# A change to a kernel

A Trainium2 kernel in raw Bass. Each change is traced through the code before it is run; then its result is given, and at the end why.

## The inputs

From the reference program:

~~~python
kernel_name = 'mk_lm_tower_d2_tok_ids512_r4_80dea3'
~~~

The reference program's inputs, by name, type and shape:

~~~text
x: int32 [1, 2048]
L0_tok_weights: float32 [64, 128]
L0_attn_Wq: float32 [128, 128]
L0_attn_bq: float32 [128]
L0_attn_Wk: float32 [128, 128]
L0_attn_bk: float32 [128]
L0_attn_Wv: float32 [128, 128]
L0_attn_bv: float32 [128]
L0_attn_Wo: float32 [128, 128]
L0_attn_bo: float32 [128]
L0_attn_gamma: float32 [128]
L0_attn_beta: float32 [128]
L0_ffn_w_gate: float32 [64, 128]
L0_ffn_w1: float32 [64, 64, 128]
L0_ffn_w2: float32 [64, 64, 128]
L0_ffn_w3: float32 [64, 64, 128]
L0_ffn_w_sg: float32 [256, 128]
L0_ffn_w_su: float32 [256, 128]
L0_ffn_w_sd: float32 [128, 256]
L1_attn_ln_w: float32 [128]
L1_attn_ln_b: float32 [128]
L1_attn_in_proj_w: float32 [1536, 128]
L1_attn_conv_w: float32 [768, 3]
L1_attn_conv_b: float32 [768]
L1_attn_x_proj_w: float32 [24, 768]
L1_attn_dt_head_w: float32 [768, 8]
L1_attn_dt_head_b: float32 [768]
L1_attn_D_param: float32 [768]
L1_attn_reduce_w: float32 [128, 768]
L1_attn_wq: float32 [128, 128]
L1_attn_wk: float32 [128, 128]
L1_attn_wv: float32 [128, 128]
L1_attn_W1: float32 [8, 16, 16]
L1_attn_b1: float32 [8, 1, 16]
L1_attn_ttt_norm_w: float32 [8, 16]
L1_attn_ttt_norm_b: float32 [8, 16]
L1_attn_lr_w: float32 [8, 1, 128]
L1_attn_lr_b: float32 [8]
L1_attn_token_idx_delta: float32 [8]
L1_attn_post_norm_w: float32 [128]
L1_attn_post_norm_b: float32 [128]
L1_attn_qnet_w: float32 [128, 128]
L1_attn_gain_q_w: float32 [128, 128]
L1_attn_gain_k_w: float32 [128, 128]
L1_ffn_W_q: float32 [128, 1024]
L1_ffn_keys: float32 [8, 64, 2, 64]
L1_ffn_down_embed: float32 [16384, 128]
L1_ffn_up_embed: float32 [16384, 128]
~~~

## The kernel

This version passes the check below. Parts that the changes do not touch are left out, as marked.

~~~python
from contextlib import ExitStack
import numpy as np
import concourse.bass as bass
from concourse import mybir
F32 = mybir.dt.float32
BF16 = mybir.dt.bfloat16
I32 = mybir.dt.int32
ACT = mybir.ActivationFunctionType
ALU = mybir.AluOpType
AX_X = mybir.AxisListType.X
T = 2048
D = 128
VOCAB = 64
# ... lines 14 to 29 left out
    def sb(self, name, shape, dt=F32):
        return self.stack.enter_context(self.nc.sbuf_tensor(f"{self.tag}_{name}", shape, dt))
    def ps(self, name, shape, dt=F32):
        return self.stack.enter_context(self.nc.psum_tensor(f"{self.tag}_{name}_ps", shape, dt))
    def sem(self, name):
        self.sems.append(self.flags.enter_context(self.nc.semaphore(f"{self.tag}_{name}")))
        return self.sems[-1]
def clear_ended(engine):
    for scope in Scope.ended:
        for sem in scope.sems:
# ... lines 40 to 64 left out
def layer_norm(nc, tag, src, dst, ones_over_d, eps, gamma=None, beta=None, add_to=None):
    HALF = CH // 2
    with Scope(nc, tag) as s:
        centred = s.sb("centred", [D, NCH, CH])
        squared = s.sb("squared", [D, NCH, CH])
        std, rstd = s.sb("std", [D, CH]), s.sb("rstd", [D, CH])
        eps_col = s.sb("eps", [D, 1])
        spread = s.sb("spread", [D, NCH, D])
        mean_ps = s.ps("mean", [D, NCH, CH])
        var_ps = s.ps("var", [D, CH])
# ... lines 75 to 79 left out
        half = lambda k: slice(k * HALF, (k + 1) * HALF)
        pair = lambda k: slice(2 * k, 2 * k + 2)
# ... lines 82 to 147 left out
U = VOCAB
NP = CH
HEADS = 8
DH = D // HEADS
HT = T // HEADS
SPLIT = 6 * DH
MAXROWS = SPLIT + 2 * HEADS
ABSENT = -1e30
def norm_columns(nc, tag, src, dst, n, ones_over_d, eps, gamma=None, beta=None, add_to=None):
    with Scope(nc, tag) as s:
        centred, squared, std, rstd = (s.sb(x, [D, n]) for x in ("centred", "squared", "std", "rstd"))
        eps_col = s.sb("eps", [D, 1])
        mean_ps, var_ps = s.ps("mean", [D, CH]), s.ps("var", [D, CH])
        S = {x: s.sem(x) for x in "eps_set mean_ready centred_ready squared_ready var_ready std_ready rstd_ready scaled done".split()}
        with nc.Block() as block:
            @block.gpsimd
            def _(pool):
                clear_ended(pool)
                pool.memset(eps_col[:], eps).then_inc(S["eps_set"], 1)
            @block.tensor
            def _(pe):
                nc.tensor.matmul(mean_ps[:, 0:n], ones_over_d[:], src, start=True, stop=True).then_inc(S["mean_ready"], 1)
                pe.wait_ge(S["squared_ready"], 1)
                nc.tensor.matmul(var_ps[:, 0:n], ones_over_d[:], squared[:], start=True, stop=True).then_inc(S["var_ready"], 1)
            @block.scalar
            def _(act):
                act.wait_ge(S["centred_ready"], 1)
                nc.scalar.activation(squared[:], centred[:], ACT.Square).then_inc(S["squared_ready"], 1)
                act.wait_ge(S["eps_set"], 1)
                act.wait_ge(S["var_ready"], 1)
                nc.scalar.activation(std[:], var_ps[:, 0:n], ACT.Sqrt, bias=eps_col[:]).then_inc(S["std_ready"], 1)
            @block.vector
            def _(dve):
                dve.wait_ge(S["mean_ready"], 1)
                nc.vector.tensor_tensor(centred[:], src, mean_ps[:, 0:n], ALU.subtract).then_inc(S["centred_ready"], 1)
                dve.wait_ge(S["std_ready"], 1)
                nc.vector.reciprocal(rstd[:], std[:]).then_inc(S["rstd_ready"], 1)
                dve.wait_ge(S["rstd_ready"], 1)
                if gamma is None:
                    nc.vector.tensor_tensor(dst, centred[:], rstd[:], ALU.mult).then_inc(S["done"], 1)
                    return
                nc.vector.scalar_tensor_tensor(out=centred[:], in0=centred[:], scalar=gamma, in1=rstd[:],
                                               op0=ALU.mult, op1=ALU.mult).then_inc(S["scaled"], 1)
                dve.wait_ge(S["scaled"], 1)
                if add_to is None:
                    nc.vector.tensor_scalar(dst, centred[:], beta, None, ALU.add).then_inc(S["done"], 1)
                else:
                    wide = lambda x: x.rearrange("p (a b) -> p a b", b=U)
                    nc.vector.scalar_tensor_tensor(out=wide(dst), in0=wide(centred[:]), scalar=beta, in1=add_to,
                                                   op0=ALU.add, op1=ALU.add).then_inc(S["done"], 1)
def embed(nc, ids, table_t, words, onehot, first, beside):
    with Scope(nc, "emb") as s:
# ... lines 200 to 202 left out
        loaded, words_loaded, vocab_set, cast, done = (s.sem(n) for n in ("loaded", "words_loaded", "vocab_set", "cast", "done"))
        with nc.Block() as block:
# ... lines 205 to 214 left out
            def _(pool):
                clear_ended(pool)
                for b in range(2):
                    pool.iota(vocab_i[b * U:(b + 1) * U, :], pattern=[[0, 1]], base=0, channel_multiplier=1).then_inc(vocab_set, 1)
            @block.vector
            def _(dve):
                dve.wait_ge(vocab_set, 2)
                nc.vector.tensor_copy(vocab_f[:], vocab_i[:]).then_inc(cast, 1)
                dve.wait_ge(cast, 1)
                dve.wait_ge(loaded, 16)
# ... lines 225 to 244 stand in the diff
        count, absent = s.sb("count", [D, HEADS]), s.sb("absent", [D, HEADS])
        absent_diag = s.sb("absent_diag", [U, HEADS, U])
        q_all = s.sb("q_all", [D, NP], BF16)
        k_all = s.sb("k_all", [D, HEADS, NP], BF16)
        t0, t1 = s.sb("t0", [D, 2, NP]), s.sb("t1", [D, 2, NP])
        part1, part2 = s.sb("part1", [D, 2, NP], BF16), s.sb("part2", [D, 2, NP], BF16)
        v_words = s.sb("v_words", [D, NB, DH])
        v_all = s.sb("v_all", [D, HEADS, NB, 4 * DH])
        word_max = s.sb("word_max", [D, NB, U])
        masked = s.sb("masked", [D, NB, HEADS, U])
        neg_max = s.sb("neg_max", [D, NB, HEADS])
        neg_parts = s.sb("neg_parts", [D, NB, HEADS, 2], BF16)
# ... lines 257 to 281 stand in the diff
                nc.gpsimd.tensor_copy(k_all[SPLIT:MAXROWS].rearrange("p h n -> p (h n)"),
                                      chooser_f[SPLIT:MAXROWS, :]).then_inc(S["chooser_ready"], 1)
            @block.tensor
            def _(pe):
                pe.wait_ge(loaded, ATT_LOADED)
                for a, w in enumerate((wk, wq)):
                    for c in range(HEADS):
                        mm = nc.tensor.matmul(proj_ps[:, a, c * U:(c + 1) * U], w[:, c * D:(c + 1) * D], xn2[:, 0:U],
# ... lines 290 to 303 left out
                for b in range(NB):
                    mm = nc.tensor.transpose(misc_ps[:].bitcast(BF16)[0:2 * HEADS, b * D:(b + 1) * D],
                                             neg_parts[:, b].rearrange("p h x -> p (h x)"), ident[:])
                mm.then_inc(S["turned"], 1)
                def scores(u):
                    pair, kb, x = u // (2 * NB), u // 2 % NB, u % 2
# ... lines 310 to 313 left out
                def values(u):
                    pair, kb, x = u // (2 * NB), u // 2 % NB, u % 2
                    pe.wait_ge(S["exp_done"], u + 1)
                    if kb == 0 and pair >= 2:
                        pe.wait_ge(S["ctx_ready"], 2 * (pair - 1))
                    nc.tensor.matmul(acc_ps[64 * x:64 * x + 64, pair % 2, :], v_all[:, 2 * pair + x, kb, :], probs[:, u % 4, :],
                                     start=(kb == 0), stop=(kb == NB - 1), skip_group_check=True).then_inc(S["pv_done"], 1)
                pe.wait_ge(S["word_max_ready"], NB)
# ... lines 322 to 329 stand in the diff
                    values(u)
                    values(u + 1)
# ... lines 332 to 342 stand in the diff
                    act.wait_ge(S["t0_ready"], a + 1)
                    nc.scalar.activation(part1[:, a, :], t0[:, a, :], ACT.Copy).then_inc(S["part1_ready"], 1)
                for a in range(2):
                    act.wait_ge(S["t1_ready"], a + 1)
                    nc.scalar.activation(part2[:, a, :], t1[:, a, :], ACT.Copy).then_inc(S["part2_ready"], 1)
# ... lines 348 to 351 left out
                nc.scalar.activation(q_all[SPLIT:MAXROWS, :], misc_ps[:].bitcast(BF16)[0:2 * HEADS, 0:NP],
                                     ACT.Copy).then_inc(S["rows_ready"], 1)
                act.wait_ge(S["absent_ready"], 1)
                for u in range(UNITS):
                    pair, x = u // (2 * NB), u % 2
                    act.wait_ge(S["st_ready"], u + 1)
                    if u >= 4:
# ... lines 359 to 364 stand in the diff
                V.reduce_sum(count[:], onehot[:].rearrange("p (h t) -> p h t", t=HT), AX_X).then_inc(S["counted"], 1)
                dve.wait_ge(S["counted"], 1)
                V.tensor_scalar(absent[:], count[:], 0.5, ABSENT, ALU.is_lt, ALU.mult).then_inc(S["absent_ready"], 1)
                dve.wait_ge(loaded, ATT_LOADED)
                dve.wait_ge(S["absent_ready"], 1)
                V.tensor_tensor(absent_diag[:], ident_f[0:U, 0:U].unsqueeze(1).broadcast_to([U, HEADS, U]),
                                absent[0:U, :].unsqueeze(2).broadcast_to([U, HEADS, U]), ALU.mult).then_inc(S["diag_ready"], 1)
# ... lines 372 to 391 left out
                    V.tensor_tensor(v_words[rows], heads(v_ps[rows, 0:D]), heads(bv[rows, :]), ALU.add).then_inc(S["v_words_ready"], 1)
# ... lines 393 to 401 left out
                V.tensor_reduce(neg_max[:].rearrange("p b h -> p (b h)"), masked[:].rearrange("p b h i -> p (b h) i"), AX_X, ALU.max,
# ... lines 403 to 405 left out
                dve.wait_ge(S["first_part"], 1)
                V.tensor_tensor(neg_parts[:, :, :, 1], neg_max[:], neg_parts[:, :, :, 0], ALU.subtract).then_inc(S["second_part"], 1)
# ... lines 408 to 429 stand in the diff
        total, nmean, var, rstd = (s.sb(x, [D, NCH]) for x in ("total", "nmean", "var", "rstd"))
        eps = s.sb("eps", [D, 1])
        turn_ps, tok_ps = s.ps("turn", [D, 2, CH]), s.ps("tok", [D, 6, CH])
        S = {n: s.sem(n) for n in ("cleared eps_set turn_ready words_ready total_ready nmean_ready centred_ready var_ready "
                                   "std_ready rstd_ready scaled_ready h_ready x_ready h_stored x_stored").split()}
        by_head = lambda ap: ap.rearrange("p (c x t) -> p c x t", x=2, t=HT)
        half = lambda ap, k: ap[:, 2 * k * D:(2 * k + 2) * D]
        pair = lambda ap, k: ap[:, 2 * k:2 * k + 2]
        wide = lambda ap, k: pair(ap, k).unsqueeze(2).broadcast_to([D, 2, D])
        by_tile = lambda ap: ap.rearrange("p (t d) -> p t d", d=D)
        cols = lambda c: slice(c * CH, (c + 1) * CH)
        bank = lambda x, c: tok_ps[:, c if x == 0 else (4 + c) % 6, :]
        with nc.Block() as block:
# ... lines 443 to 450 left out
            def _(pe):
                for k in range(2):
                    for t in range(2):
                        mm = nc.tensor.transpose(turn_ps[:, k, t * D:(t + 1) * D], src[:, (2 * k + t) * D:(2 * k + t + 1) * D],
# ... lines 455 to 461 left out
                for c in range(NCH):
                    pe.wait_ge(S["scaled_ready"], c // 2 + 1)
                    if c >= 2:
                        pe.wait_ge(S["h_stored"], c - 1)
                    nc.tensor.matmul(bank(1, c), scaled[:, c * D:(c + 1) * D], onehot[:, cols(c)], start=True,
                                     stop=True).then_inc(S["x_ready"], 1)
            @block.scalar
            def _(act):
# ... lines 470 to 478 stand in the diff
                                                 bias=nmean[:, t:t + 1], accum_out=var[:, t:t + 1])
                    x.then_inc(S["var_ready"], 1)
                    act.wait_ge(S["var_ready"], k + 1)
                    nc.scalar.activation(pair(rstd, k), pair(var, k), ACT.Sqrt, scale=(1.0 + EPS_2) / D,
                                         bias=eps[:]).then_inc(S["std_ready"], 1)
                for c in range(NCH):
                    act.wait_ge(S["x_ready"], c + 1)
                    nc.scalar.activation(xn[:, cols(c)], bank(1, c), ACT.Identity, scale=scale,
                                         bias=shift).then_inc(S["x_stored"], 1)
            @block.vector
# ... lines 489 to 494 stand in the diff
                    V.tensor_scalar(pair(nmean, k), pair(total, k), -1.0 / D, None, ALU.mult).then_inc(S["nmean_ready"], 1)
                    dve.wait_ge(S["nmean_ready"], k + 1)
                    V.tensor_tensor(by_tile(half(centred, k)), by_tile(half(words, k)), wide(nmean, k),
                                    ALU.add).then_inc(S["centred_ready"], 1)
                def scale_rows(k):
                    dve.wait_ge(S["std_ready"], k + 1)
                    V.reciprocal(pair(rstd, k), pair(rstd, k)).then_inc(S["rstd_ready"], 1)
# ... lines 502 to 504 left out
                def keep(c):
                    dve.wait_ge(S["h_ready"], c + 1)
                    V.tensor_copy(h[:, cols(c)], bank(0, c)).then_inc(S["h_stored"], 1)
# ... lines 508 to 514 left out
def lay_out_attention(inp):
# ... lines 516 to 520 left out
    masks = np.zeros((D, 4), np.float32)
# ... lines 522 to 525 left out
    chooser = np.zeros((HEADS, 2, HEADS, NP), np.float32)
    for h in range(HEADS):
        chooser[h, :, h] = 1.0
    return {
        "ids": a["x"].astype(np.int32).reshape(T),
        "table_t": np.ascontiguousarray(a["L0_tok_weights"].T),
# ... lines 532 to 540 stand in the diff
EXPERTS = 64
INTER = 64
PAIRS = EXPERTS // 2
TOP_K = 6
BIG = 3.0e38
TT = T // D
def router(nc, w_gate, row_masks, loaded, ident, xn, comb_a, comb_b):
    TT = NP // D
    with Scope(nc, "rt") as s:
# ... lines 550 to 556 left out
        total = s.sb("total", [D, TT])
# ... lines 558 to 562 left out
        S = {n: s.sem(n) for n in ("scores_ready stored top_ready cut left_ready shifted exp_ready "
                                   "chosen_ready masked total_ready inverse_ready weight_ready turned part_ready "
                                   "rest_ready a_ready rest2_ready b_ready").split()}
        wide = lambda ap: ap.broadcast_to([D, TT, EXPERTS])
        with nc.Block() as block:
# ... lines 568 to 571 left out
            def _(pe):
                pe.wait_ge(loaded, 32)
                for t in range(TT):
                    mm = nc.tensor.matmul(score_ps[:, t, :], xn[:, t * D:(t + 1) * D], w_gate[:],
# ... lines 576 to 591 left out
            def _(dve):
                dve.wait_ge(S["scores_ready"], 1)
                nc.vector.tensor_copy(score[:], score_ps[:]).then_inc(S["stored"], 1)
# ... lines 595 to 620 left out
                nc.vector.scalar_tensor_tensor(out=rest[:], in0=part[:], scalar=row_masks[:, 0:1],
                                               in1=comb_ps[:], op0=ALU.mult,
                                               op1=ALU.add).then_inc(S["rest_ready"], 1)
                dve.wait_ge(S["a_ready"], 1)
                nc.vector.tensor_tensor(rest2[:], rest[:], comb_a[:],
                                        ALU.subtract).then_inc(S["rest2_ready"], 1)
                dve.wait_ge(S["rest2_ready"], 1)
                nc.vector.tensor_scalar(comb_b[:], rest2[:], row_masks[:, 1:2], None,
                                        ALU.mult).then_inc(S["b_ready"], 1)
# ... lines 630 to 636 stand in the diff
        gate = s.sb("gate", [D, 2, NP])
        gated = s.sb("gated", [D, 2, NP])
        hidden = s.sb("hidden", [D, 2, NP])
        x1_ps, x3_ps, cb_ps = s.ps("x1", [D, 2, CH]), s.ps("x3", [D, 2, CH]), s.ps("cb", [D, 2, CH])
        out_ps = s.ps("out", [D, CH])
        S = {n: s.sem(n) for n in ("pick_ready x1_ready x3_ready cb_ready gate_ready gated_ready hidden_ready "
                                   "out_done stored").split()}
        with nc.Block() as block:
# ... lines 645 to 693 left out
            def _(dve):
                for n in range(ITEMS):
# ... lines 696 to 700 left out
                    if n < 2:
                        nc.vector.tensor_tensor(hidden[:, b, :], gate[:, b, :], x3_ps[:, b, :], ALU.mult).then_inc(S["gated_ready"], 1)
                        dve.wait_ge(S["gated_ready"], n + 1)
                        dve.sem_inc(S["hidden_ready"], 1)
                        continue
                    nc.vector.tensor_tensor(gated[:, b, :], gate[:, b, :], x3_ps[:, b, :], ALU.mult).then_inc(S["gated_ready"], 1)
                    dve.wait_ge(S["gated_ready"], n + 1)
# ... lines 708 to 714 stand in the diff
    routed = np.stack([w1.transpose(0, 2, 1), w3.transpose(0, 2, 1), w2], axis=2)
    sg, su, sd = a["L0_ffn_w_sg"], a["L0_ffn_w_su"], a["L0_ffn_w_sd"]
    shared = np.stack([np.stack([sg[i * D:(i + 1) * D].T, su[i * D:(i + 1) * D].T, sd[:, i * D:(i + 1) * D].T], 1)
                       for i in range(2)])
    packed = np.concatenate([shared, routed]).reshape((2 + PAIRS) * D, 3 * D)
    masks = np.zeros((D, 2), np.float32)
# ... lines 721 to 726 left out
PK_HEADS = 8
N_KEYS = 64
TOPK = 16
GROUPS = 2 * PK_HEADS
# ... lines 731 to 733 left out
CAND = sum(ROWS)
NSIM = GROUPS * N_KEYS
def product_key_weights(s):
    return {n: s.sb(f"pk_{n}", shape) for n, shape in dict(
        wq=[N_KEYS, GROUPS, D], keys=[N_KEYS, GROUPS, N_KEYS], up=[CAND, D], w=[D, NSIM + CAND]).items()}
def fetch_product_keys(sp, dram, k, loaded):
    flat = lambda ap: ap.rearrange("p a b -> p (a b)")
    for dst, src in ((flat(k["wq"][:]), "pk_wq"), (flat(k["keys"][:]), "pk_keys"), (k["up"][:], "pk_up"),
                     (k["w"][:, NSIM:], "pk_down")):
        sp.dma_start(dst, dram[src]).then_inc(loaded, 16)
def product_keys(nc, weights, ident, xn, h, out):
    with Scope(nc, "pk") as s:
# ... lines 746 to 749 left out
        for b in range(2):
            buf.append({n: s.sb(f"{n}{b}", shape) for n, shape in dict(
# ... lines 752 to 754 left out
                scaled=[D, PK_HEADS, CAND], quarter=[D, PK_HEADS // 2, CAND], pair=[D, PK_HEADS // 4, CAND],
# ... lines 756 to 758 left out
        out_ps = s.ps("out", [D, CH])
        S = {n: s.sem(n) for n in ("sims_ready xd_ready top_a cut_a top1_done "
                                   "cand_ready gelu_ready top_b cut_b top_c cut_c shifted exp_ready lowered others_ready masked "
                                   "total inverse scaled quartered paired wt_ready gwt_ready out_ready copied stored").split()}
        flat = lambda ap: ap.rearrange("p a b -> p (a b)")
        tile = lambda n: slice(n * D, n * D + D)
        with nc.Block() as block:
# ... lines 766 to 769 left out
                    sp.dma_start(out[tile(n), :], tokens[:, n, :]).then_inc(S["stored"], 16)
                sp.wait_ge(S["stored"], 16 * TT)
            @block.gpsimd
            def _(pool):
                clear_ended(pool)
                P = nc.gpsimd
# ... lines 776 to 815 left out
                    P.tensor_tensor(B["scaled"][:], B["masked"][:],
                                    B["inverse"][:].unsqueeze(2).broadcast_to([D, PK_HEADS, CAND]),
                                    ALU.mult).then_inc(S["scaled"], 1)
# ... lines 819 to 826 left out
                    P.tensor_tensor(B["pair"][:], B["quarter"][:, 0:PK_HEADS // 4, :], B["quarter"][:, PK_HEADS // 4:, :],
                                    ALU.add).then_inc(S["paired"], 1)
# ... lines 829 to 857 left out
                        mm = nc.tensor.matmul(wt_ps[:, 0:D], buf[n % 2]["pair"][:, g, :], ident[:], start=(g == 0),
                                              stop=(g == PK_HEADS // 4 - 1), skip_group_check=True)
# ... lines 860 to 974 left out
    wq = a["L1_ffn_W_q"].T.reshape(GROUPS, N_KEYS, D).transpose(1, 0, 2).reshape(N_KEYS, GROUPS * D)
# ... lines 976 to 979 left out
MB = 8
NMB = T // MB
RW = MB * HEADS
QUAD = 4
EXT = DH + 1
TTT_EPS = 1e-6
WIN = 5
GROUP = 3
BAND = D + 2 * WIN
# ... lines 989 to 1015 left out
        S = {x: s.sem(x) for x in (
            "norm_loaded gains_loaded lr_loaded pk_loaded projected cos_done sin_done rotated kv_done target_done "
            "ev_ready ev_stored lr_ready lr_stored eta_done eta_k_done edges sc_ready sc_masked mx_ready nmx_ready "
            "ex_ready inv_ready g_ready diag_ready out_ready stored pk_ready pk_stored consts padded prep prepared "
            "krow_ready set small_done").split()}
        cols = lambda c: slice(c * CH, (c + 1) * CH)
        order, at = [], {}
# ... lines 1023 to 1165 left out
                    mm = nc.tensor.matmul(pr[x // 8][:, x % 8 * N_KEYS:(x % 8 + 1) * N_KEYS], pk["wq"][:, x, :], pk["keys"][:, x, :],
                                          start=(x % 8 == 0), stop=(x % 8 == 7), skip_group_check=True)
# ... lines 1168 to 1296 left out
                    V.tensor_copy(gain[:, cols(c)], (pr[2], pr[3], pr[4], sc_ps)[c][:]).then_inc(S["stored"], 1)
# ... lines 1298 to 1304 left out
    for dst, src in ((k["head_cols"][:], "ttt_head_cols"), (k["head_rows"][:], "ttt_head_rows"),
                     (k["mask_ab"][:].rearrange("p a b c -> p (a b c)"), "ttt_mask_ab"),
                     (k["tok"][:, 0:MB], "ttt_inv"), (k["g"][:], "ttt_g"),
                     (k["w0"][:, 0:DH], "ttt_w0"), (k["b0"][RW:D, 0:DH], "ttt_b0")):
# ... lines 1309 to 1314 left out
        raw=[s.sb(f"raw{b}", [D, QUAD, 2, MB]) for b in range(2)],
# ... lines 1316 to 1323 left out
    for half, (src, off) in enumerate(((kT, MB), (qT, 0))):
# ... lines 1325 to 1327 left out
        P.tensor_copy(chain["raw"][b][:, :, half, :], x)
# ... lines 1329 to 1340 left out
        i_ = P.tensor_tensor(chain["up"][b][0:RW, j], kr[:, j, :].unsqueeze(1).broadcast_to([RW, HEADS, DH]),
                             constants["head_rows"][:].unsqueeze(2).broadcast_to([RW, HEADS, DH]), ALU.mult)
# ... lines 1343 to 1358 left out
        first, kq, raw, ab, up, bup, em, g2, z_part, grad = (chain[x] for x in (
            "first", "kq", "raw", "ab", "up", "bup", "em", "g2", "z_part", "grad"))
# ... lines 1361 to 1370 left out
        S = {n: s.sem(n) for n in (
            "kq_ready em_ready up_ready bup_ready gram_ready ab_ready z_ready z_stored var_done "
            "gz_done prod_done prod2_done r2_done root_done gzc_done zr_done factor_done cr_done w_done "
            "part_done grad_done state_ready zbar_ready w_stored zbar_stored").split()}
# ... lines 1375 to 1543 left out
        scaled = s.sb("scaled", [D, NCH, CH])
        var = s.sb("var", [D, NCH, CH // DH])
        eps = s.sb("eps", [D, 1])
        turn_ps = s.ps("turn", [D, NCH, CH])
# ... lines 1548 to 1660 left out
NT = 6
NS = 8
K3 = 3 * NS
XD = 96 + K3
# ... lines 1665 to 1812 left out
                def split(c):
                    cols = slice(c * CH, (c + 1) * CH)
                    dve.wait_ge(S["part1_ready"], c + 1)
                    nc.vector.scalar_tensor_tensor(out=rest[:, cols], in0=part1[:, cols], scalar=masks[:, 0:1],
                                                   in1=xd[:, cols], op0=ALU.mult, op1=ALU.add).then_inc(S["rest_ready"], 1)
# ... lines 1818 to 1846 left out
def longhorn_scan(nc, weights, loaded, ident, xn, xc, xd, xd_parts, picks, h_red, beside):
# ... lines 1848 to 1852 left out
    ST, QS = 3, 3
# ... lines 1854 to 2144 left out
def lay_out_lh(inp):
# ... lines 2146 to 2152 left out
    for j in range(3):
        for copy in range(3 if j else 1):
            at = 32 * j + NS * copy
# ... lines 2156 to 2164 left out
    masks = np.zeros((XD, 2), np.float32)
# ... lines 2166 to 2176 left out
    return {
# ... lines 2178 to 2185 left out
        "lh_spread": spread.reshape(D, NCH * XD),
        "gn_q": np.ascontiguousarray(a["L1_attn_gain_q_w"].T), "gn_k": np.ascontiguousarray(a["L1_attn_gain_k_w"].T),
        "gn_band": band, "qnet": np.ascontiguousarray(a["L1_attn_qnet_w"].T),
    }
def tower(nc, dram, out):
# ... lines 2191 to 2202 stand in the diff
            moe_w = [a.sb(f"moe_w{b}", [D, 3, D]) for b in range(WB)]
# ... lines 2204 to 2228 stand in the diff
            tp_loaded = a.sem("tp_loaded")
            constants, constants_loaded = chain_constants(a), a.sem("constants_loaded")
            def fetch_projections(sp):
                for dst, src in zip(tp_weights, ("ttt_wk", "ttt_wkp", "ttt_wq", "ttt_wqp", "ttt_wv")):
                    sp.dma_start(dst[:], dram[src]).then_inc(tp_loaded, 16)
                fetch_constants(sp, dram, constants, constants_loaded)
            with Scope(nc, "l1s") as b:
# ... lines 2236 to 2240 left out
                longhorn_inputs(nc, dram, xn, xc, xd, xd_parts, picks,
                                beside=lambda sp: fetch_longhorn(sp, dram, ls_weights, ls_loaded))
                longhorn_scan(nc, ls_weights, ls_loaded, ident, xn, xc, xd, xd_parts, picks, h_red, beside=fetch_projections)
            gain = a.sb("gain", [D, T])
            hidden = a.sb("hidden", [D, T])
            pk = product_key_weights(a)
            qnet, qnet_loaded = a.sb("qnet", [D, D]), a.sem("qnet_loaded")
            with Scope(nc, "l1t") as b:
# ... lines 2249 to 2252 left out
                raw = b.sb("raw", [D, T])
# ... lines 2254 to 2264 left out
                with Scope(nc, "gn") as e:
                    ttt_prepare(nc, dram, tp_weights, tp_loaded, constants, constants_loaded, ident, xn, kT, qT, rows, eta,
                                kv=hidden, trig=(raw, tokens[:].rearrange("p a b -> p (a b)")),
                                gn=(spare[:, 0:T], spare[:, T:2 * T + 2 * WIN]), sc=e.sb("sc", [D, TT, BAND]), gain=gain,
                                chain=chain, pk=pk, turned=turned, beside=fetch_for_finish)
# ... lines 2270 to 2276 stand in the diff
                layer_norm(nc, "ln_g", h, xn, ones_over_d, 1e-5)
                product_keys(nc, pk, ident, xn, h, out)
    clear_all(nc)
def kernel(**inputs):
# ... lines 2281 to 2287 left out
    for name, a in laid_out.items():
        arrays[f"in_{name}"] = np.ascontiguousarray(a)
        dram[name] = nc.dram_tensor(f"in_{name}", a.shape, mybir.dt.from_np(a.dtype), kind="ExternalInput").ap()
# ... lines 2291 to 2294 left out
~~~

## The check

Each version is built for the chip and then run in the instruction-level simulator with its race detector on. The run must end, and the outputs must be finite and agree with the reference within bounds. A version can fail by a data race, a semaphore race, a deadlock, NaN or inf, wrong values, a read of memory that it has not written, or a refusal by the build. The simulator fills memory that was never written with NaN and refuses most reads of bytes that still belong to an earlier tile. The race detector takes semaphore waits and drains, with what follows from them, as order. Queue order serves between TensorE's matmuls and transposes, except in the row-tile case below; on another engine it does not order a compute instruction's write after an earlier compute instruction's read, whatever the distance. It also counts as data races, when nothing orders them, two engines on one PSUM bank and 32-partition quadrant, reads included; two matmuls from different row tiles of one tiling mode into one bank and quadrant; and two Pool instructions in which different Q7 cores both read or both write the same 16 partitions, the cores being counted from each operand's start partition. A wait on an engine's compute instruction covers its earlier compute instructions. Most reads of SBUF or PSUM bytes last written under another tensor's name are refused, padding included.

## Change 1, to the kernel above

~~~diff
--- before.py
+++ after.py
@@ -225,20 +225,23 @@
                 nc.vector.tensor_scalar(onehot[:], ids_i[:], vocab_f[:, 0:1], None, ALU.is_equal).then_inc(done, 1)
 def attention_weights(s):
     return {n: s.sb(f"att_{n}", shape) for n, shape in dict(
-        wq=[D, HEADS * D], wk=[D, HEADS * D], bq=[D, HEADS], bk=[D, HEADS], wv=[D, D], bv=[D, D], wo=[DH, HEADS, D],
-        bo=[D, 1], masks=[D, 4], chooser=[MAXROWS, HEADS * NP]).items()}
-ATT_LOADED = 16 * 10
+        wq=[D, HEADS * D], wk=[D, HEADS * D], bq=[D, HEADS], bk=[D, HEADS], wv=[D, D], bv=[D, D], wo=[D, D],
+        masks=[D, 4], chooser=[MAXROWS, HEADS * NP]).items()}
+ATT_LOADED = 16 * 9
 def fetch_attention(sp, dram, k, loaded):
     for dst, src in ((k["wk"][:], "att_wk"), (k["wq"][:], "att_wq"), (k["bk"][:], "att_bk"), (k["bq"][:], "att_bq"),
                      (k["masks"][:], "att_masks"), (k["wv"][:], "att_wv"), (k["chooser"][SPLIT:], "att_chooser"),
-                     (k["wo"][:].rearrange("p a b -> p (a b)"), "att_wo"), (k["bo"][:], "att_bo")):
+                     (k["wo"][:], "att_wo")):
         sp.dma_start(dst, dram[src]).then_inc(loaded, 16)
     sp.dma_start(k["bv"][:], dram["att_bv"].partition_broadcast(D)).then_inc(loaded, 16)
-def attention0(nc, weights, loaded, ident_f, xn2, onehot, ao, beside):
+def attention0(nc, weights, loaded, ident_f, xn2, words, onehot, lines, lines_loaded, hl, xl, beside):
     NB = NP // D
     UNITS = HEADS * NB
-    wq, wk, bq, bk, wv, bv, wo, bo, masks, chooser_f = (weights[n] for n in (
-        "wq", "wk", "bq", "bk", "wv", "bv", "wo", "bo", "masks", "chooser"))
+    TILES = HEADS // 2
+    PARTS = ((0, 2), (2, 3), (3, 4))
+    wq, wk, bq, bk, wv, bv, wo, masks, chooser_f = (weights[n] for n in (
+        "wq", "wk", "bq", "bk", "wv", "bv", "wo", "masks", "chooser"))
+    bo_row, gamma_row, beta_row = (lines[:, x, :] for x in range(3))
     with Scope(nc, "att") as s:
         ident = s.sb("ident", [D, D], BF16)
         ones = s.sb("ones", [U, D])
@@ -257,25 +260,39 @@
         probs = s.sb("probs", [D, 4, NP])
         rsum = s.sb("rsum", [D, NP])
         ctx = s.sb("ctx", [DH, HEADS, NP])
+        ctx_rows = s.sb("ctx_rows", [D, NP])
+        base, added, scaled, normed, squares = (s.sb(x, [D, TILES, D]) for x in ("base", "added", "scaled", "normed", "squares"))
+        total, nmean, var, rstd = (s.sb(x, [D, 2 * TILES]) for x in ("total", "nmean", "var", "rstd"))
+        eps_col = s.sb("eps", [D, 1])
         st_ps = s.ps("st", [D, 4, CH])
         acc_ps = s.ps("acc", [D, 2, CH])
         v_ps, misc_ps = s.ps("v", [D, CH]), s.ps("misc", [D, CH])
         proj_ps = acc_ps
+        tile_ps = [v_ps[:, 0:D], misc_ps[:, 0:D], st_ps[:, 0, 0:D], st_ps[:, 1, 0:D]]
+        turn_ps = [st_ps[:, 2, :], st_ps[:, 3, :], acc_ps[:, 0, :]]
+        moved = [s.sem(f"moved{p}") for p in range(TILES)]
         S = {n: s.sem(n) for n in (
             "zeroed ones_set ident_ready chooser_ready counted absent_ready diag_ready absent_spread proj_ready v_ready "
             "t0_ready part1_ready t1_ready part2_ready stacked copied v_words_ready v_all_ready s_ready word_max_ready "
             "masked_ready neg_ready first_part second_part turned rows_ready st_ready exp_done pv_done rsum_ready "
-            "ctx_ready out_ready out_stored").split()}
+            "ctx_ready base_turned base_ready eps_set out_ready added_ready total_ready nmean_ready squared std_ready "
+            "rstd_ready scaled_ready hl_ready normed_ready normed_turned xl_stored").split()}
         by_word = lambda ap: ap.rearrange("p (c i) -> p c i", i=U)
         with nc.Block() as block:
             @block.sync
             def _(sp):
                 beside(sp)
+                for p in range(TILES):
+                    sp.wait_ge(S["ctx_ready"], 2 * (p + 1))
+                    for c in range(HEADS):
+                        sp.dma_start(ctx_rows[DH * c:DH * c + DH, p * D:(p + 1) * D].rearrange("p (h i) -> p h i", i=U),
+                                     ctx[:, 2 * p:2 * p + 2, c * U:(c + 1) * U]).then_inc(moved[p], 16)
             @block.gpsimd
             def _(pool):
                 clear_ended(pool)
                 nc.gpsimd.memset(v_all[:], 0.0).then_inc(S["zeroed"], 1)
                 nc.gpsimd.memset(ones[:], 1.0).then_inc(S["ones_set"], 1)
+                nc.gpsimd.memset(eps_col[:], 1e-5).then_inc(S["eps_set"], 1)
                 pool.wait_ge(loaded, ATT_LOADED)
                 nc.gpsimd.tensor_copy(ident[:], ident_f[:]).then_inc(S["ident_ready"], 1)
                 pool.wait_ge(S["ident_ready"], 1)
@@ -322,8 +339,23 @@
                 pe.wait_ge(S["rows_ready"], 1)
                 pe.wait_ge(S["chooser_ready"], 1)
                 pe.wait_ge(S["copied"], HEADS - 1)
+                def output(p):
+                    pe.wait_ge(moved[p], 16 * HEADS)
+                    pe.wait_ge(S["base_ready"], 2)
+                    nc.tensor.matmul(tile_ps[p], ctx_rows[:, p * D:(p + 1) * D], wo[:], start=True, stop=True,
+                                     skip_group_check=True).then_inc(S["out_ready"], 1)
+                def turn(k):
+                    lo, hi = PARTS[k]
+                    pe.wait_ge(S["normed_ready"], k + 1)
+                    for t in range(lo, hi):
+                        mm = nc.tensor.transpose(turn_ps[k][:, (t - lo) * D:(t - lo + 1) * D], normed[:, t, :], ident_f[:])
+                    mm.then_inc(S["normed_turned"], 1)
                 for u in range(4):
                     scores(u)
+                pe.wait_ge(S["v_words_ready"], 2)
+                for n, x in enumerate((xn2, words)):
+                    mm = nc.tensor.transpose(v_ps[:, (n + 1) * D:(n + 2) * D], x[:], ident_f[:])
+                mm.then_inc(S["base_turned"], 1)
                 pe.wait_ge(S["v_all_ready"], 2)
                 pe.wait_ge(S["t0_ready"], 2)
                 for u in range(0, UNITS, 2):
@@ -332,11 +364,12 @@
                     if u + 4 < UNITS:
                         scores(u + 4)
                         scores(u + 5)
-                pe.wait_ge(S["ctx_ready"], HEADS)
-                for c in range(HEADS):
-                    mm = nc.tensor.matmul(misc_ps[:].rearrange("p (h i) -> p h i", i=U), wo[:, c, :], ctx[:, :, c * U:(c + 1) * U],
-                                          start=(c == 0), stop=(c == HEADS - 1))
-                mm.then_inc(S["out_ready"], 1)
+                    if u in (18, 26):
+                        output((u - 18) // 8)
+                output(2)
+                output(3)
+                for k in range(len(PARTS)):
+                    turn(k)
             @block.scalar
             def _(act):
                 for a in range(2):
@@ -359,6 +392,33 @@
                         act.wait_ge(S["pv_done"], u - 3)
                     nc.scalar.activation(probs[:, u % 4, :], st_ps[:, u % 4, :], ACT.Exp, scale=float(DH) ** -0.5,
                                          bias=absent[:, 2 * pair + x:2 * pair + x + 1]).then_inc(S["exp_done"], 1)
+                def deviation(k, second):
+                    lo, hi = PARTS[k]
+                    x, at = (hl, TILES) if second else (added, 0)
+                    n = 2 * k + second + 1
+                    act.wait_ge(S["nmean_ready"], n)
+                    for t in range(lo, hi):
+                        i_ = nc.scalar.activation(squares[:, t, :], x[:, t, :], ACT.Square, bias=nmean[:, at + t:at + t + 1],
+                                                  accum_out=var[:, at + t:at + t + 1])
+                    i_.then_inc(S["squared"], 1)
+                    act.wait_ge(S["squared"], n)
+                    nc.scalar.activation(rstd[:, at + lo:at + hi], var[:, at + lo:at + hi], ACT.Sqrt, scale=1.0 / D,
+                                         bias=eps_col[:]).then_inc(S["std_ready"], 1)
+                def keep(k):
+                    lo, hi = PARTS[k]
+                    act.wait_ge(S["normed_turned"], k + 1)
+                    nc.scalar.activation(xl[:, lo * D:hi * D], turn_ps[k][:, 0:(hi - lo) * D], ACT.Copy).then_inc(S["xl_stored"], 1)
+                act.wait_ge(S["eps_set"], 1)
+                nc.scalar.activation(var[:, 0:1], eps_col[:], ACT.Sqrt)
+                deviation(0, 0)
+                deviation(0, 1)
+                deviation(1, 0)
+                keep(0)
+                deviation(1, 1)
+                deviation(2, 0)
+                keep(1)
+                deviation(2, 1)
+                keep(2)
             @block.vector
             def _(dve):
                 V = nc.vector
@@ -408,22 +468,76 @@
                 dve.wait_ge(S["zeroed"], 1)
                 dve.wait_ge(S["v_words_ready"], 2)
                 by_head = count[:].unsqueeze(2).unsqueeze(3).broadcast_to([D, HEADS, NB, DH])
-                V.tensor_tensor(v_all[:, :, :, 0:DH], v_words[:].unsqueeze(1).broadcast_to([D, HEADS, NB, DH]), by_head,
+                V.tensor_tensor(v_all[:, :, :, 2 * DH:3 * DH], v_words[:].unsqueeze(1).broadcast_to([D, HEADS, NB, DH]), by_head,
                                 ALU.mult).then_inc(S["v_all_ready"], 1)
-                V.tensor_copy(v_all[:, :, :, 2 * DH:3 * DH], by_head).then_inc(S["v_all_ready"], 1)
-                for pair in range(HEADS // 2):
+                V.tensor_copy(v_all[:, :, :, 0:DH], by_head).then_inc(S["v_all_ready"], 1)
+                dve.wait_ge(S["base_turned"], 1)
+                dve.wait_ge(lines_loaded, 48)
+                for x, line in enumerate((bo_row, beta_row)):
+                    V.tensor_tensor(base[:, x, :], v_ps[:, (x + 1) * D:(x + 2) * D], line, ALU.add).then_inc(S["base_ready"], 1)
+                def context(pair):
                     dve.wait_ge(S["pv_done"], 2 * NB * (pair + 1))
+                    V.reciprocal(rsum[0:64 + DH, :], acc_ps[0:64 + DH, pair % 2, :]).then_inc(S["rsum_ready"], 1)
+                    dve.wait_ge(S["rsum_ready"], pair + 1)
                     for x in range(2):
-                        h, at = 2 * pair + x, 64 * x
-                        V.reciprocal(rsum[at:at + DH, :], acc_ps[at + 32:at + 32 + DH, pair % 2, :]).then_inc(S["rsum_ready"], 1)
-                        dve.wait_ge(S["rsum_ready"], h + 1)
-                        V.tensor_tensor(ctx[:, h, :], acc_ps[at:at + DH, pair % 2, :], rsum[at:at + DH, :],
-                                        ALU.mult).then_inc(S["ctx_ready"], 1)
-                dve.wait_ge(S["out_ready"], 1)
-                V.scalar_tensor_tensor(out=by_word(ao[:]), in0=by_word(misc_ps[:]), scalar=bo[:],
-                                       in1=xn2[:, 0:U].unsqueeze(1).broadcast_to([D, HEADS, U]), op0=ALU.add,
-                                       op1=ALU.add).then_inc(S["out_stored"], 1)
-def to_tokens(nc, ident, onehot, src, scale, shift, h, xn):
+                        V.tensor_tensor(ctx[:, 2 * pair + x, :], acc_ps[64 * x + 32:64 * x + 32 + DH, pair % 2, :],
+                                        rsum[64 * x:64 * x + DH, :], ALU.mult).then_inc(S["ctx_ready"], 1)
+                def add_words(t):
+                    dve.wait_ge(S["out_ready"], t + 1)
+                    V.tensor_tensor(added[:, t, :], tile_ps[t], base[:, 0, :], ALU.add).then_inc(S["added_ready"], 1)
+                def mean(k, second):
+                    lo, hi = PARTS[k]
+                    x, at = (hl, TILES) if second else (added, 0)
+                    n = 2 * k + second + 1
+                    dve.wait_ge(S["hl_ready"] if second else S["added_ready"], hi)
+                    V.reduce_sum(total[:, at + lo:at + hi], x[:, lo:hi, :], AX_X).then_inc(S["total_ready"], 1)
+                    dve.wait_ge(S["total_ready"], n)
+                    V.tensor_scalar(nmean[:, at + lo:at + hi], total[:, at + lo:at + hi], -1.0 / D, None,
+                                    ALU.mult).then_inc(S["nmean_ready"], 1)
+                def inverse(k, second):
+                    lo, hi = PARTS[k]
+                    at, n = TILES * second, 2 * k + second + 1
+                    dve.wait_ge(S["std_ready"], n)
+                    V.reciprocal(rstd[:, at + lo:at + hi], rstd[:, at + lo:at + hi]).then_inc(S["rstd_ready"], 1)
+                    dve.wait_ge(S["rstd_ready"], n)
+                def first_norm(k):
+                    lo, hi = PARTS[k]
+                    dve.wait_ge(S["nmean_ready"], 2 * k + 1)
+                    for t in range(lo, hi):
+                        V.scalar_tensor_tensor(out=scaled[:, t, :], in0=added[:, t, :], scalar=nmean[:, t:t + 1], in1=gamma_row,
+                                               op0=ALU.add, op1=ALU.mult).then_inc(S["scaled_ready"], 1)
+                    inverse(k, 0)
+                    dve.wait_ge(S["scaled_ready"], hi)
+                    for t in range(lo, hi):
+                        V.scalar_tensor_tensor(out=hl[:, t, :], in0=scaled[:, t, :], scalar=rstd[:, t:t + 1], in1=base[:, 1, :],
+                                               op0=ALU.mult, op1=ALU.add).then_inc(S["hl_ready"], 1)
+                    mean(k, 1)
+                def second_norm(k):
+                    lo, hi = PARTS[k]
+                    inverse(k, 1)
+                    for t in range(lo, hi):
+                        i_ = V.tensor_scalar(normed[:, t, :], hl[:, t, :], nmean[:, TILES + t:TILES + t + 1],
+                                             rstd[:, TILES + t:TILES + t + 1], ALU.add, ALU.mult)
+                    i_.then_inc(S["normed_ready"], 1)
+                context(0)
+                context(1)
+                dve.wait_ge(S["base_ready"], 2)
+                add_words(0)
+                context(2)
+                add_words(1)
+                mean(0, 0)
+                context(3)
+                first_norm(0)
+                add_words(2)
+                mean(1, 0)
+                second_norm(0)
+                first_norm(1)
+                add_words(3)
+                mean(2, 0)
+                second_norm(1)
+                first_norm(2)
+                second_norm(2)
+def to_tokens(nc, ident, onehot, src, hl, scale, shift, h, xn):
     EPS_1, EPS_2 = 1e-5, 1e-6
     with Scope(nc, "tok") as s:
         words, centred, scaled, squares = (s.sb(x, [D, NP]) for x in ("words", "centred", "scaled", "squares"))
@@ -470,9 +584,6 @@
                 act.wait_ge(S["eps_set"], 1)
                 nc.scalar.activation(rstd[:, 0:1], eps[:], ACT.Sqrt)
                 for k in range(2):
-                    act.wait_ge(S["turn_ready"], k + 1)
-                    nc.scalar.activation(half(words, k), turn_ps[:, k, 0:2 * D], ACT.Copy).then_inc(S["words_ready"], 1)
-                for k in range(2):
                     act.wait_ge(S["nmean_ready"], k + 1)
                     for t in range(2 * k, 2 * k + 2):
                         x = nc.scalar.activation(squares[:, t * D:(t + 1) * D], words[:, t * D:(t + 1) * D], ACT.Square,
@@ -489,6 +600,9 @@
             def _(dve):
                 V = nc.vector
                 def centre(k):
+                    dve.wait_ge(S["turn_ready"], k + 1)
+                    V.tensor_tensor(by_tile(half(words, k)), by_tile(turn_ps[:, k, 0:2 * D]), hl[:, 2 * k:2 * k + 2, :],
+                                    ALU.add).then_inc(S["words_ready"], 1)
                     dve.wait_ge(S["words_ready"], k + 1)
                     V.reduce_sum(pair(total, k), by_tile(half(words, k)), AX_X).then_inc(S["total_ready"], 1)
                     dve.wait_ge(S["total_ready"], k + 1)
@@ -532,9 +646,8 @@
         "att_wq": rep(a["L0_attn_Wq"]), "att_wk": rep(a["L0_attn_Wk"]),
         "att_bq": repb(a["L0_attn_bq"]), "att_bk": repb(a["L0_attn_bk"]),
         "att_wv": np.ascontiguousarray(a["L0_attn_Wv"].T), "att_bv": a["L0_attn_bv"],
-        "att_wo": np.ascontiguousarray(a["L0_attn_Wo"].T.reshape(HEADS, DH, D).transpose(1, 0, 2)).reshape(DH, HEADS * D),
-        "att_bo": a["L0_attn_bo"].reshape(D, 1),
-        "att_gamma": a["L0_attn_gamma"].reshape(D, 1), "att_beta": a["L0_attn_beta"].reshape(D, 1),
+        "att_wo": np.ascontiguousarray(a["L0_attn_Wo"].T),
+        "att_bo": a["L0_attn_bo"], "att_gamma": a["L0_attn_gamma"], "att_beta": a["L0_attn_beta"],
         "att_masks": masks, "att_chooser": chooser.reshape(2 * HEADS, HEADS * NP), "ident": np.eye(D, dtype=np.float32),
         "ones_over_d": np.full((D, D), 1.0 / D, np.float32),
     }
@@ -630,7 +743,7 @@
 WB = 4
 def fetch_expert(sp, dram, w, w_loaded, n):
     sp.dma_start(w[n % WB][:].rearrange("p b d -> p (b d)"), dram["moe_w"][n * D:(n + 1) * D, :]).then_inc(w_loaded[n % WB], 16)
-def experts(nc, dram, w, w_loaded, ident, ident_loaded, xn, h, comb_a, comb_b):
+def experts(nc, dram, w, w_loaded, ident, ident_loaded, xn, out, comb_a, comb_b):
     ITEMS = 2 + PAIRS
     with Scope(nc, "moe") as s:
         pick = s.sb("pick", [D, EXPERTS * INTER], BF16)
@@ -708,7 +821,7 @@
                     dve.wait_ge(S["cb_ready"], n - 1)
                     nc.vector.tensor_tensor(hidden[:, b, :], gated[:, b, :], cb_ps[:, b, :], ALU.mult).then_inc(S["hidden_ready"], 1)
                 dve.wait_ge(S["out_done"], ITEMS)
-                nc.vector.tensor_tensor(h[:], h[:], out_ps[:], ALU.add).then_inc(S["stored"], 1)
+                nc.vector.tensor_copy(out[:], out_ps[:]).then_inc(S["stored"], 1)
 def lay_out_moe(inp):
     a = {k: np.asarray(v) for k, v in inp.items()}
     w1, w3, w2 = (a[f"L0_ffn_{n}"].reshape(PAIRS, D, D) for n in ("w1", "w3", "w2"))
@@ -2191,12 +2304,14 @@
     with Scope(nc, "top") as s:
         h, xn = s.sb("h", [D, T]), s.sb("xn", [D, T])
         ones_over_d, ident = s.sb("ones_over_d", [D, D]), s.sb("ident", [D, D])
-        norms = s.sb("norms", [D, 6])
+        norms = s.sb("norms", [D, 4])
         norms_loaded = s.sem("norms_loaded")
         with Scope(nc, "l0") as a:
             onehot = a.sb("onehot", [D, T])
             words, xw = a.sb("words", [D, 2 * U]), a.sb("xw", [D, 2 * U])
-            ao, hl, xl = (a.sb(n, [D, NP]) for n in ("ao", "hl", "xl"))
+            moe_out, xl = (a.sb(n, [D, NP]) for n in ("moe_out", "xl"))
+            hl = a.sb("hl", [D, HEADS // 2, D])
+            lines, lines_loaded = a.sb("lines", [D, 3, D]), a.sem("lines_loaded")
             comb_a, comb_b = a.sb("comb_a", [D, NP], BF16), a.sb("comb_b", [D, NP], BF16)
             att, att_loaded = attention_weights(a), a.sem("att_loaded")
             w_gate, row_masks, rt_loaded = a.sb("rt_w_gate", [D, EXPERTS]), a.sb("rt_masks", [D, 2]), a.sem("rt_loaded")
@@ -2204,25 +2319,24 @@
             moe_ident = a.sb("moe_ident", [D, EXPERTS])
             moe_loaded, moe_ident_loaded = [a.sem(f"moe_w{b}_loaded") for b in range(WB)], a.sem("moe_ident_loaded")
             def fetch_after_attention(sp):
-                for n, name in enumerate(("att_gamma", "att_beta", "ln1_w", "ln1_b", "post_w", "post_b")):
+                for n, name in enumerate(("att_bo", "att_gamma", "att_beta")):
+                    sp.dma_start(lines[:, n, :], dram[name].partition_broadcast(D)).then_inc(lines_loaded, 16)
+                for n, name in enumerate(("ln1_w", "ln1_b", "post_w", "post_b")):
                     sp.dma_start(norms[:, n:n + 1], dram[name]).then_inc(norms_loaded, 16)
                 for dst, src in ((w_gate, "rt_gate"), (row_masks, "rt_masks")):
                     sp.dma_start(dst[:], dram[src]).then_inc(rt_loaded, 16)
                 sp.dma_start(moe_ident[:], dram["moe_ident"]).then_inc(moe_ident_loaded, 16)
                 for n in range(WB):
                     fetch_expert(sp, dram, moe_w, moe_loaded, n)
-                sp.wait_ge(norms_loaded, 16 * 6)
+                sp.wait_ge(norms_loaded, 16 * 4)
             embed(nc, dram["ids"], dram["table_t"], words, onehot,
                   first=((ones_over_d[:], dram["ones_over_d"]), (ident[:], dram["ident"])),
                   beside=lambda sp: fetch_attention(sp, dram, att, att_loaded))
             norm_columns(nc, "ln_a", words[:], xw[:], 2 * U, ones_over_d, 1e-5)
-            attention0(nc, att, att_loaded, ident, xw, onehot, ao, beside=fetch_after_attention)
-            norm_columns(nc, "ln_b", ao[:], hl[:], NP, ones_over_d, 1e-5, gamma=norms[:, 0:1], beta=norms[:, 1:2],
-                         add_to=words[:, 0:U].unsqueeze(1).broadcast_to([D, HEADS, U]))
-            norm_columns(nc, "ln_c", hl[:], xl[:], NP, ones_over_d, 1e-5)
+            attention0(nc, att, att_loaded, ident, xw, words, onehot, lines, lines_loaded, hl, xl, beside=fetch_after_attention)
             router(nc, w_gate, row_masks, rt_loaded, ident, xl, comb_a, comb_b)
-            experts(nc, dram, moe_w, moe_loaded, moe_ident, moe_ident_loaded, xl, hl, comb_a, comb_b)
-            to_tokens(nc, ident, onehot, hl, norms[:, 2:3], norms[:, 3:4], h, xn)
+            experts(nc, dram, moe_w, moe_loaded, moe_ident, moe_ident_loaded, xl, moe_out, comb_a, comb_b)
+            to_tokens(nc, ident, onehot, moe_out, hl, norms[:, 0:1], norms[:, 1:2], h, xn)
         with Scope(nc, "l1a") as a:
             h_red = a.sb("h_red", [D, T])
             tp_weights = [a.sb(n, [D, D]) for n in ("tp_wk", "tp_wkp", "tp_wq", "tp_wqp", "tp_wv")]
@@ -2270,7 +2384,7 @@
                 ttt_chain(nc, constants, chain, ident, kT, qT, rows, eta, zbar, scratch, tokens, piece_written, tokens_read)
                 ttt_finish(nc, g_col, b_col, cols_loaded, ident, qT, zbar, scratch, tokens, piece_written, tokens_read, raw,
                            beside=lambda sp: sp.dma_start(qnet[:], dram["qnet"]).then_inc(qnet_loaded, 16))
-                layer_norm(nc, "ln_f", raw, hidden, ones_over_d, TTT_EPS, gamma=norms[:, 4:5], beta=norms[:, 5:6])
+                layer_norm(nc, "ln_f", raw, hidden, ones_over_d, TTT_EPS, gamma=norms[:, 2:3], beta=norms[:, 3:4])
             mix(nc, qnet, qnet_loaded, h_red, hidden, gain, h)
             with Scope(nc, "l1f") as b:
                 xn = b.sb("xn", [D, T])
~~~

### Trace

1. The diff, hunk by hunk.
 - Weights: `wo` becomes [D, D], `bo` goes, `ATT_LOADED = 16 * 9`.
 - `attention0` allocations: adds `ctx_rows`, `base`/`added`/`scaled`/`normed`/`squares`, small statistics, `tile_ps` and `turn_ps` over v, misc, st and acc banks, and `moved[4]`.
 - Sync: 8 DMAs per pair from `ctx` to `ctx_rows`. Pool: memset of `eps_col`.
 - TensorE: two transposes into `v_ps`, `output(p)`, `turn(k)`.
 - ScalarE: a dummy Sqrt into `var[:, 0:1]`, `deviation`, `keep`.
 - VectorE: `v_all` columns exchanged, one reciprocal per pair over `rsum[0:64 + DH]`, two norms by tile.
 - `to_tokens`: the words evacuation moves to VectorE and adds `hl`.
 - `lay_out_attention`: `wo` layout, `bo` one-dimensional.
 - `experts`: copies to `out`. `tower`: `norms` 4 wide, `lines`, calls replaced.

2. Load count. The loop sends wk, wq, bk, bq, masks, wv, chooser and wo, which is 8, and `bv` is the ninth. 16*9 matches. `norms_loaded` gets 4 loads and waits for 64. `lines_loaded` gets 3 loads and VectorE waits for 48. These close.

3. Layout. T is 2048 and NP is 512, so NB is 4, UNITS is 32 and there are 4 tiles. `ctx_rows[16c + d, 128p + 64h + i]` takes `ctx[d, 2p + h, 64c + i]`. The new `wo` row 16c + d is the old `wo[d, c, :]`. `output(p)` therefore gives rows (h, i) of two heads, the old `misc_ps` columns transposed. `base` is `xn2` transposed plus bo, and `words` transposed plus beta. The 128 columns are two halves of 64 words, matching the two `vocab_i` halves. Values agree.

4. `v_all` exchange. Counts go to columns 0:16 and values to 32:48. So `acc_ps` rows 64x..64x+15 are denominators and 64x+32..64x+47 are numerators. The new multiply reads exactly these. Columns 16:32 and 48:64 stay 0.0 from the memset.

5. Is the wide reciprocal finite? It reads rows 0..79. Rows 16..31 and 48..63 of accumulator half 0 are sums of products with 0.0, so they are exact zeros, and `rsum` gets inf there. The multiply reads `rsum[0:16]` and `rsum[64:80]` only, so inf reaches no output. The check text demands finite outputs; whether an unread inf in SBUF stops the run is not settled by the printed text. This remains a second risk.

6. PSUM banks.
 - The transposes into `v_ps` follow `wait_ge(S["v_words_ready"], 2)`, after the VectorE reads. `output(0)` follows `base_ready` 2.
 - `output(1)` uses misc after `rows_ready`.
 - `output(2)` and `output(3)` use st banks 0 and 1, last read by exp of units 28 and 29. `values` waits `exp_done` 29 and 30 before them.
 - `turn` uses st banks 2 and 3 after exp 30 and 31, and acc bank 0 after `normed_ready` 3, which VectorE posts after `context(2)`.
 
 All close.

7. Is there a deadlock? `output(0)` at u = 18 needs `ctx_ready` 2. VectorE posts it after `pv_done` 8. `add_words(0)` needs only that output. u = 24 needs `ctx_ready` 4, posted by `context(1)` before `add_words(0)`. `output(1)` at u = 26 needs `moved[1]`, hence `ctx_ready` 4. `context(3)` needs `pv_done` 32, issued in the loop before `output(2)`. ScalarE's order gives `std_ready` 1..6 as (0,0), (0,1), (1,0), (1,1), (2,0), (2,1), and the VectorE means and inverses use the same numbers. `keep(0)` stands after `deviation(1, 0)`, whose `mean(1, 0)` is issued before `second_norm(0)`. No cycle.

8. `rsum` reuse. Old code: reciprocal h=0 on rows 0:16, wait 1, multiply h=0; reciprocal h=1 on rows 64:80, wait `rsum_ready` 2, multiply h=1; then reciprocal h=2 on rows 0:16. The wait for 2 is on an instruction issued after multiply h=0, so it covered that read. The wait for 3 likewise covered multiply h=1 before reciprocal h=3.

9. New code, pair 0: wait `pv_done` 8; reciprocal writes `rsum[0:80]`; wait `rsum_ready` 1; two multiplies read rows 0:16 and 64:80 and post `ctx_ready` 1 and 2. Pair 1: `dve.wait_ge(S["pv_done"], 16)`, then `V.reciprocal(rsum[0:64 + DH, :], ...)` writes the same bytes. Does anything order this write after the two reads? VectorE has no wait on `ctx_ready`. Could `pv_done` 16 carry it? Units 8..15 have pair 1, and `if kb == 0 and pair >= 2` skips the `ctx_ready` wait. `output` first appears at u = 18. ScalarE's exp waits use `st_ready` and `pv_done`, not `ctx_ready`. So nothing follows from the multiplies before that reciprocal. The `rsum_ready` 2 wait comes after the new write.

10. Pair 2: `pv_done` 24 includes u = 16, which waited `ctx_ready` 2, and that covers pair 0 only. `add_words(0)` waits `out_ready` 1, which rests on `moved[0]`, again `ctx_ready` 2. The reads of `context(1)` are not covered either. For pair 3, `pv_done` 32 includes u = 24, which waited `ctx_ready` 4; `out_ready` 2 also gives 4. The reads of `context(2)`, ctx 5 and 6, are uncovered. The check's detector does not take queue order on VectorE for a write after an earlier read. The fault of step 9 is thus present on every schedule.

11. ScalarE dummy: `nc.scalar.activation(var[:, 0:1], eps_col[:], ACT.Sqrt)` posts nothing, and `deviation(0, 0)` writes `var[:, 0:1]` through `accum_out` after only a wait on `nmean_ready` 1, which does not depend on the dummy. This is a write after a write with only queue order between. It is likely a race too, though the stated rule names the write after a read.

12. Remaining places. Each `moved[p]` is awaited at its full 128, as the Trainium skill's DMA page requires of several DMAs sharing one semaphore. In `to_tokens` the VectorE add reads one PSUM and one SBUF operand, which the PSUM page permits, after `turn_ready`. `moe_out` is wholly written by the copy after `out_done`. These close.

13. Ranking. The unordered overwrite of `rsum` by `context(1)` after the reads of `context(0)` is certain by the check's own rule. The unread inf could be met slightly earlier if intermediate values are policed, and the `var` double write comes later. The forecast is a data race on `rsum`.

Verdict before the run: it fails with a data race (chance of passing: 7 in 100).

### Result

The version failed with a data race.

~~~text
RaceCondition: Single-core race (core 0)
WRITE(att_rsum) without proper synchronization with prior op READ(att_rsum) which is DVE instruction #30, but this WRITE is only synchronized with DVE instructions through #29.
Prior Instruction I-601 : DVE TensorTensor wait:S[att_rsum_ready]>=1 out=[dt.float32@att_ctx_set:[[4096, 16], [1, 512]]] in=[dt.float32@att_acc_ps_set+32768:[[1024, 16], [1, 512]], dt.float32@att_rsum_set:[[512, 16], [1, 512]]] op=AluOpType.mult  update:S[att_ctx_ready]++1
Current Instruction I-604 : DVE Reciprocal wait:S[att_pv_done]>=16 out=[dt.float32@att_rsum_set:[[512, 80], [1, 512]]] in=[dt.float32@att_acc_ps_set+512:[[1024, 80], [1, 512]]]  update:S[att_rsum_ready]++1
~~~

## Trying a fix

Step 9 found it: I-604, reciprocal of `context(1)`, overwrites `rsum` rows that I-601, VectorE instruction #30, reads; its synchronization reaches #29. A wait for `ctx_ready` at `2 * pair` must precede each later reciprocal. Step 11's unordered dummy write of `var` is mended too.

~~~diff
--- before.py
+++ after.py
@@ -410,5 +410,5 @@
                     nc.scalar.activation(xl[:, lo * D:hi * D], turn_ps[k][:, 0:(hi - lo) * D], ACT.Copy).then_inc(S["xl_stored"], 1)
                 act.wait_ge(S["eps_set"], 1)
-                nc.scalar.activation(var[:, 0:1], eps_col[:], ACT.Sqrt)
+                nc.scalar.activation(rstd[:, 0:1], eps_col[:], ACT.Sqrt)
                 deviation(0, 0)
                 deviation(0, 1)
@@ -478,4 +478,6 @@
                 def context(pair):
                     dve.wait_ge(S["pv_done"], 2 * NB * (pair + 1))
+                    if pair:
+                        dve.wait_ge(S["ctx_ready"], 2 * pair)
                     V.reciprocal(rsum[0:64 + DH, :], acc_ps[0:64 + DH, pair % 2, :]).then_inc(S["rsum_ready"], 1)
                     dve.wait_ge(S["rsum_ready"], pair + 1)
~~~

Each new wait asks for 2, 4 or 6 increments, all posted by multiplies earlier in VectorE's own stream, so it covers both reads and cannot deadlock. The dummy now writes `rstd[:, 0:1]`, and the wait on `squared` precedes its next write, as in `to_tokens`. No space is added. Remaining risks are the unread inf in `rsum` and a race or a space fault in left-out lines; the printed waits otherwise close, so passing is likely. Chance of passing: 82 in 100.

The patched version passed the check.

The run confirms that both hunks together pass the check; the patched version was not run on a chip. The `ctx_ready` wait cures the fault and keeps the merged reciprocal. The cause's "must precede each later reciprocal" is too wide: the last one was already covered, since `mean(0, 0)` waits for `added_ready` 2, so the wait at 6 is spare. The move of the dummy from `var` to `rstd` was not tested alone and is not proven necessary.

## Why change 1 failed

The deciding rule is the check's own: outside TensorE, queue order does not order a compute instruction's write after an earlier compute instruction's read, at any distance. Before the change there was one reciprocal per head, so each `rsum_ready` wait after the first was for a reciprocal issued after the previous multiply, and so covered that multiply's read.

Checker only, by the Vector page's model (not run on a chip): a held instruction starts after all earlier Vector instructions finish. The second multiply reads PSUM from row 96, quadrant 3. The reciprocal reads from row 0, quadrant 0, so it is held.

The trace in hindsight. The forecast was right. Step 9 decided it, tracing `pv_done` 16 back to units without a `ctx_ready` wait; step 8 named the old protection correctly.

Step 10 is false in "The reads of `context(2)`, ctx 5 and 6, are uncovered": `mean(0, 0)` waits for `added_ready` 2 before `context(3)`. `add_words(1)`, issued after those multiplies, posts that value, so they are covered. Its pair 2 finding holds.

Step 5's doubt is settled: the patched version keeps the wide reciprocal over zero rows and passes. Step 11's double write to `var[:, 0:1]` is absent from the patched version, whose dummy writes `rstd[:, 0:1]`; whether it alone would be reported is not run.

To carry over. When per-head VectorE work on one scratch buffer is merged into fewer instructions, check that some wait before each rewrite still covers the last read, and follow waits on other engines back to a semaphore posted by that read or by a later compute instruction of the same engine. Count every wait between the two, including those in helper functions called in between.
